# A change to a kernel

A Trainium2 kernel in raw Bass. Each change is traced through the code before it is run; then its result is given, and at the end why.

## The inputs

From the reference program:

~~~python
kernel_name = 'mk_xattn_ffn_d2_seqx_r8_c8d6c7'
~~~

The reference program's inputs, by name, type and shape:

~~~text
x: float32 [8, 256, 128]
ctx_1024: float32 [8, 64, 128]
mask_Bx1x1xS2_ik0: int32 [8, 1, 1, 64]
mask_1x1xSxS2_ik0: int32 [1, 1, 256, 64]
L0_xattn_Wq: float32 [128, 128]
L0_xattn_Wk: float32 [128, 128]
L0_xattn_Wv: float32 [128, 128]
L0_xattn_Wp: float32 [128, 128]
L0_xattn_bp: float32 [128]
L0_ffn_Wg: float32 [128, 16]
L0_ffn_bg: float32 [16]
L0_ffn_bias: float32 [16]
L0_ffn_W1: float32 [16, 128, 256]
L0_ffn_b1: float32 [16, 256]
L0_ffn_W2: float32 [16, 256, 128]
L0_ffn_b2: float32 [16, 128]
L1_xattn_Wq: float32 [128, 128]
L1_xattn_bq: float32 [128]
L1_xattn_Wk: float32 [128, 128]
L1_xattn_bk: float32 [128]
L1_xattn_Wv: float32 [128, 128]
L1_xattn_bv: float32 [128]
L1_ffn_Wg: float32 [128, 8]
L1_ffn_W1: float32 [8, 128, 512]
L1_ffn_b1: float32 [8, 512]
L1_ffn_W2: float32 [8, 512, 128]
L1_ffn_b2: float32 [8, 128]
~~~

## The kernel

This version passes the check below. Parts that the changes do not touch are left out, as marked.

~~~python
from contextlib import ExitStack
import concourse.bass as bass
from concourse import mybir
ALU = mybir.AluOpType
ACT = mybir.ActivationFunctionType
AX = mybir.AxisListType
F32 = mybir.dt.float32
BF16 = mybir.dt.bfloat16
I32 = mybir.dt.int32
U32 = mybir.dt.uint32
P = 128
B, S, D = 8, 256, 128
S2 = 64
H, DH = 16, 8
TOK = B * S
NT = TOK // P
QT = S // P
NC = H // 2
# ... lines 19 to 23 left out
KR = NP * 2 * DH
MASK = 2.0 ** 100
E0N, F0 = 16, 256
UP0 = TOK
REG0 = 2 * TOK + P
PAD0 = E0N * REG0
U = 8
NB0 = 2 * TOK // P + E0N
E1N, F1, CAP = 8, 512, 256
UP1 = 2 * CAP
REG1 = 3 * CAP
ROW = D + 1
# ... lines 36 to 38 left out
def tensors(nc, ctx):
    m = Named()
    def sb(name, shape, dt=F32):
        return ctx.enter_context(nc.sbuf_tensor(name, shape, dt))
    m.ident = sb("ident", [P, P])
    m.identb = sb("identb", [P, P], BF16)
    m.upper = sb("upper", [P, P], BF16)
    m.upperf = sb("upperf", [P, P])
    m.onesb = sb("onesb", [P, P], BF16)
    m.sel = sb("sel", [80, NC, P], BF16)
    m.hmask = sb("hmask", [KR, 2])
    m.iota_e = sb("iota_e", [P, E0N])
# ... lines 51 to 57 stand in the diff
    m.wp = sb("wp", [P, P])
    m.bp = sb("bp", [P, P])
    m.bq = sb("bq", [P, 1])
    m.bk = sb("bk", [P, 1])
    m.bv = sb("bv", [P, P])
    m.wg0 = sb("wg0", [P, E0N])
    m.bg0 = sb("bg0", [P, 2, E0N])
    m.bgs = sb("bgs", [P, E0N])
    m.wg1 = sb("wg1", [P, E1N])
    m.w1_0 = sb("w1_0", [P, E0N * F0])
    m.w2_0 = sb("w2_0", [P, 2, E0N * D])
    m.b1_0 = sb("b1_0", [P, E0N, 2])
    m.b2_0 = sb("b2_0", [P, E0N * D])
    m.b1_1 = sb("b1_1", [P, E1N, 4])
    m.x = sb("x", [P, NT, D])
    m.ctxr = sb("ctxr", [P, 4, P])
    m.ctxT = sb("ctxT", [P, 512])
# ... lines 75 to 77 left out
    m.krep = sb("krep", [KR, NC, B, S2], BF16)
    m.mi = sb("mi", [P, 2, S2], I32)
# ... lines 80 to 85 stand in the diff
    m.st = sb("st", [P, 2, 2, QT, 6])
    m.mv = sb("mv", [P, 2, 2, QT, 2])
# ... lines 88 to 103 left out
    m.pT = sb("pT", [P, NC, S])
# ... lines 105 to 123 left out
    m.wa = sb("wa", [P, NT, E1N])
    m.wb = sb("wb", [P, NT])
# ... lines 126 to 138 stand in the diff
    m.xb = sb("xb", [P, 8, ROW])
    m.xbT = sb("xbT", [P, 2, S])
    m.hb = sb("hb", [P, 2, F0])
    m.hT = sb("hT", [P, 2, 4 * S])
# ... lines 143 to 145 left out
    m.ps = [ctx.enter_context(nc.psum_tensor(f"ps{i}", [P, 512], F32)) for i in range(8)]
    m.w1_1 = m.w1_0[:, :].rearrange("p (e f) -> p e f", e=E1N)
    m.w2_1 = m.w2_0[:, :, :].rearrange("p g (e d) -> p (g e d)", e=E0N).rearrange("p (e g d) -> p e g d", e=E1N, g=4)
# ... lines 149 to 161 stand in the diff
        m = tensors(nc, ctx)
        xs0 = nc.dram_tensor("xs0", [PAD0 + P, ROW], F32).ap()
        xs1 = nc.dram_tensor("xs1", [E1N * REG1, ROW], F32).ap()
        ys = [nc.dram_tensor(f"ys{L}", [2 * TOK, D], F32).ap() for L in (0, 1)]
        PA, PT_, PO, PM, PJ, PG = m.ps[0:2], m.ps[2:4], m.ps[4], m.ps[5], m.ps[6], m.ps[7]
        sem = Named()
        sem.in_q = ctx.enter_context(nc.semaphore("in_q"))
        sem.in_l1 = ctx.enter_context(nc.semaphore("in_l1"))
        sem.in_small = ctx.enter_context(nc.semaphore("in_small"))
        sem.zero_ok = ctx.enter_context(nc.semaphore("zero_ok"))
# ... lines 172 to 180 stand in the diff
        sem.in_ffn = ctx.enter_context(nc.semaphore("in_ffn"))
        sem.in_w1 = ctx.enter_context(nc.semaphore("in_w1"))
        sem.filled = ctx.enter_context(nc.semaphore("filled"))
        sem.v_step = ctx.enter_context(nc.semaphore("v_step"))
        sem.a_step = ctx.enter_context(nc.semaphore("a_step"))
        sem.g_step = ctx.enter_context(nc.semaphore("g_step"))
        sem.ctx_ps = ctx.enter_context(nc.semaphore("ctx_ps"))
        sem.ctx_ok = ctx.enter_context(nc.semaphore("ctx_ok"))
        sem.k_ps = ctx.enter_context(nc.semaphore("k_ps"))
        sem.k_split = ctx.enter_context(nc.semaphore("k_split"))
        sem.krep_in = ctx.enter_context(nc.semaphore("krep_in"))
        sem.kst_ok = ctx.enter_context(nc.semaphore("kst_ok"))
        sem.v_ps = ctx.enter_context(nc.semaphore("v_ps"))
        sem.v_ok = ctx.enter_context(nc.semaphore("v_ok"))
        sem.sub_ps = ctx.enter_context(nc.semaphore("sub_ps"))
        sem.keep_ok = ctx.enter_context(nc.semaphore("keep_ok"))
        sem.live_ps = ctx.enter_context(nc.semaphore("live_ps"))
        sem.live_ok = ctx.enter_context(nc.semaphore("live_ok"))
        sem.var1 = ctx.enter_context(nc.semaphore("var1"))
        sem.guess1 = ctx.enter_context(nc.semaphore("guess1"))
        sem.xn_ok = ctx.enter_context(nc.semaphore("xn_ok"))
        sem.xn_ps = ctx.enter_context(nc.semaphore("xn_ps"))
        sem.xnT_ok = ctx.enter_context(nc.semaphore("xnT_ok"))
        sem.q_ps = ctx.enter_context(nc.semaphore("q_ps"))
        sem.qf_ok = ctx.enter_context(nc.semaphore("qf_ok"))
        sem.qh_ok = ctx.enter_context(nc.semaphore("qh_ok"))
        sem.qr_ok = ctx.enter_context(nc.semaphore("qr_ok"))
        sem.qm_ok = ctx.enter_context(nc.semaphore("qm_ok"))
        sem.ql_ok = ctx.enter_context(nc.semaphore("ql_ok"))
        sem.a_ps = ctx.enter_context(nc.semaphore("a_ps"))
        sem.mx_ok = ctx.enter_context(nc.semaphore("mx_ok"))
        sem.mx_ps = ctx.enter_context(nc.semaphore("mx_ps"))
        sem.rm_ok = ctx.enter_context(nc.semaphore("rm_ok"))
        sem.t_ps = ctx.enter_context(nc.semaphore("t_ps"))
        sem.pT_ok = ctx.enter_context(nc.semaphore("pT_ok"))
        sem.o_ps = ctx.enter_context(nc.semaphore("o_ps"))
        sem.oT_ok = ctx.enter_context(nc.semaphore("oT_ok"))
        sem.on_ps = ctx.enter_context(nc.semaphore("on_ps"))
        sem.att_ok = ctx.enter_context(nc.semaphore("att_ok"))
        sem.at_ps = ctx.enter_context(nc.semaphore("at_ps"))
        sem.attT_ok = ctx.enter_context(nc.semaphore("attT_ok"))
        sem.pj_ps = ctx.enter_context(nc.semaphore("pj_ps"))
        sem.x1_ok = ctx.enter_context(nc.semaphore("x1_ok"))
        sem.var2 = ctx.enter_context(nc.semaphore("var2"))
        sem.guess2 = ctx.enter_context(nc.semaphore("guess2"))
        sem.xl_ok = ctx.enter_context(nc.semaphore("xl_ok"))
        sem.xl2_ok = ctx.enter_context(nc.semaphore("xl2_ok"))
        sem.xl_ps = ctx.enter_context(nc.semaphore("xl_ps"))
        sem.xlT_ok = ctx.enter_context(nc.semaphore("xlT_ok"))
        sem.lg_ps = ctx.enter_context(nc.semaphore("lg_ps"))
        sem.lg_ok = ctx.enter_context(nc.semaphore("lg_ok"))
        sem.oh_ok = ctx.enter_context(nc.semaphore("oh_ok"))
        sem.rank_ps = ctx.enter_context(nc.semaphore("rank_ps"))
        sem.slot_ok = ctx.enter_context(nc.semaphore("slot_ok"))
        sem.cnt_ps = ctx.enter_context(nc.semaphore("cnt_ps"))
        sem.gate_d = ctx.enter_context(nc.semaphore("gate_d"))
        sem.gate_e = ctx.enter_context(nc.semaphore("gate_e"))
        sem.gate_ok = ctx.enter_context(nc.semaphore("gate_ok"))
        sem.table_ok = ctx.enter_context(nc.semaphore("table_ok"))
        sem.pad_ok = ctx.enter_context(nc.semaphore("pad_ok"))
        sem.padded = ctx.enter_context(nc.semaphore("padded"))
        sem.mbc_ok = ctx.enter_context(nc.semaphore("mbc_ok"))
        sem.bx_ps = ctx.enter_context(nc.semaphore("bx_ps"))
        sem.bxT_ok = ctx.enter_context(nc.semaphore("bxT_ok"))
        sem.place_ok = ctx.enter_context(nc.semaphore("place_ok"))
        sem.bh_ps = ctx.enter_context(nc.semaphore("bh_ps"))
        sem.bw_ok = ctx.enter_context(nc.semaphore("bw_ok"))
        sem.bh_ok = ctx.enter_context(nc.semaphore("bh_ok"))
        sem.by_ps = ctx.enter_context(nc.semaphore("by_ps"))
        sem.by_ok = ctx.enter_context(nc.semaphore("by_ok"))
        sem.ex_ps = ctx.enter_context(nc.semaphore("ex_ps"))
        sem.exT_ok = ctx.enter_context(nc.semaphore("exT_ok"))
        sem.eh_ps = ctx.enter_context(nc.semaphore("eh_ps"))
        sem.ehT_ok = ctx.enter_context(nc.semaphore("ehT_ok"))
        sem.ey_ps = ctx.enter_context(nc.semaphore("ey_ps"))
        sem.ey_ok = ctx.enter_context(nc.semaphore("ey_ok"))
        sem.eb_in = ctx.enter_context(nc.semaphore("eb_in"))
        sem.xo_ok = ctx.enter_context(nc.semaphore("xo_ok"))
        sem.stored = ctx.enter_context(nc.semaphore("stored"))
# ... lines 260 to 265 left out
        wq, wk, wv, vb = m.wq, m.wk, m.wv, m.vb
        EN = [E0N, E1N]
        block = ctx.enter_context(nc.Block())
        def wait(eng, which, value):
            if not isinstance(value, int) or value > 0:
                eng.wait_ge(which, value)
        def eight(engine, table, j, top):
# ... lines 273 to 278 stand in the diff
                    if 0 <= i + lead < B:
                        stage(L, i + lead, *more)
        def store(sp, b):
            sp.wait_ge(sem.xo_ok, b + 1)
            sp.dma_start(out.rearrange("b s d -> (b s) d")[b * S:(b + 1) * S, :].rearrange("(t p) d -> p t d", p=P),
# ... lines 284 to 298 stand in the diff
                                 (m.w2_0[:, 0, EE * D:(EE + 2) * D].rearrange("p (e d) -> p e d", e=2), a["L0_ffn_W2"][E, 0:P, :].rearrange("e f d -> f e d")),
                                 (m.w2_0[:, 1, EE * D:(EE + 2) * D].rearrange("p (e d) -> p e d", e=2), a["L0_ffn_W2"][E, P:2 * P, :].rearrange("e f d -> f e d")),
                                 (m.b2_0[:, EE * D:(EE + 2) * D], a["L0_ffn_b2"][E].rearrange("e d -> (e d)").partition_broadcast(P))):
# ... lines 302 to 308 stand in the diff
                             m.padrow[:]).then_inc(sem.filled, 16)
# ... lines 310 to 313 left out
            def k_rows(L):
                for i, part in enumerate(K_PART):
                    sp.wait_ge(sem.k_split, 3 * L + part + 1)
                    if i == 0 and L == 1:
                        sp.wait_ge(sem.kst_ok, 1)
                    sp.dma_start(m.krep[16 * i:16 * i + 16, :, :, :].rearrange("r c b k -> r c (b k)"),
# ... lines 320 to 325 stand in the diff
                if n >= 3:
                    sp.wait_ge(sem.t_ps, 4 * (n - 2))
                for i, part in enumerate(Q_PART):
                    sp.wait_ge(ready[part], n + 1)
                    sp.dma_start(m.qst[16 * i:16 * i + 16, n % 3, :, :], src[part][:, n % 2, :]).then_inc(qst_in[n % 3], 16)
            def back_rows(L, b):
                n = B * L + b
                if b == 0:
                    for done in back[L]:
                        sp.wait_ge(done, 16 * (NB0 if L == 0 else 2 * E1N) // len(back[L]))
                if n >= 2:
                    sp.wait_ge(sem.mbc_ok, n - 1)
                for k in range(2):
                    sp.dma_start(m.yl[:, n % 2, k, :, :],
# ... lines 340 to 353 stand in the diff
            sp.wait_ge(sem.padded, 16 * E0N)
            sp.wait_ge(sem.filled, 16 * (1 + E1N + 4))
            def load_block(j, u, wait):
# ... lines 357 to 361 left out
                sp.dma_start(m.xb[:, u, :], xs0[bass.ds(r, P), :]).then_inc(xb_in[u], 16)
# ... lines 363 to 365 left out
            sp.wait_ge(sem.by_ok, NB0)
# ... lines 367 to 374 left out
            sp.wait_ge(sem.table_ok, 2)
            for done in sent[1]:
                sp.wait_ge(done, 16 * NT)
            for e in range(E1N):
# ... lines 379 to 381 left out
                for h in range(2):
                    sp.dma_start(m.xb[:, 2 * (e % 4) + h, :], xs1[bass.ds(r + h * P, P), :]).then_inc(xb_in[e % 4], 16)
# ... lines 384 to 388 left out
            sp.wait_ge(sem.stored, 16 * B)
# ... lines 390 to 424 stand in the diff
                    pe.wait_ge(read[bank][0], read[bank][1])
            def xn_transpose(L, b):
# ... lines 427 to 430 left out
                for t in range(QT):
                    i = pe.transpose(PM[:, t * P:(t + 1) * P], m.xn[:, n % 2, t, :], m.ident[:])
                i.then_inc(sem.xn_ps, 1)
# ... lines 434 to 440 stand in the diff
                mm(PJ[:, 0:S], wq[L][:], m.xnT[:, n % 2, :]).then_inc(sem.q_ps, 1)
# ... lines 442 to 455 left out
                i.then_inc(sem.a_ps, 1)
# ... lines 457 to 462 stand in the diff
                    i = pe.transpose(PG[:, :].bitcast(BF16)[64:64 + H, S + t * P:S + (t + 1) * P], m.mx[:, n % 2, t, :], m.identb[:])
                i.then_inc(sem.mx_ps, 1)
            def scores_T(L, b, u):
# ... lines 466 to 471 stand in the diff
                    o = PT_[u % 2][:, c * S:(c + 1) * S]
                    mm(o, m.sel[:, 2 * u + c, :], m.rm[:, n % 2, :], start=(c == 0), stop=False, skip_group_check=True)
                    i = mm(o, m.kst[:, b, 2 * u + c, :, :], m.qst[:, n % 3, 2 * u + c, :], start=False, stop=True,
                           skip_group_check=True)
# ... lines 476 to 483 stand in the diff
                for c in range(NC):
# ... lines 485 to 505 left out
                read["PJ"] = (sem.x1_ok, b + 1)
# ... lines 507 to 521 left out
                read["PG"] = (sem.oh_ok, n + 1)
# ... lines 523 to 526 left out
            def ranks(L, b):
# ... lines 528 to 530 left out
                read["PG"] = (sem.slot_ok, n + 1)
# ... lines 532 to 536 left out
                mm(o[1], m.onesb[:], m.s1[:, n % 2, :, 0:EN[L]], start=False, stop=True, skip_group_check=True).then_inc(sem.rank_ps, 1)
            def counts(L):
                pe.wait_ge(sem.slot_ok, B * (L + 1))
                mm(PG[:, 0:2 * EN[L]], m.onesb[:], m.s2[:, (B - 1) % 3, :, 0:EN[L]]).then_inc(sem.cnt_ps, 1)
            def order(L):
                o = [(xn_transpose, 2), (scores_T, 0, 0), (scores_T, 0, 1), (q_product, 2)]
                if L == 0:
                    o += [(att_transpose, -1), (scores, 1, 0), (ranks, -2), (scores_T, 0, 2), (project, -1)]
                else:
# ... lines 546 to 555 stand in the diff
                    pe.wait_ge(xb_in[u], (s - u) * (16 // U) + 16)
                    pe.transpose(m.ps[u % 2][:, 0:P], m.xb[:, u, 0:D], m.ident[:]).then_inc(sem.bx_ps, 1)
# ... lines 558 to 617 left out
        def _(dve):
            done = [0]
            def then(i):
                done[0] += 1
                i.then_inc(sem.v_step, 1)
                dve.wait_ge(sem.v_step, done[0])
            tt, ts, stt, copy = dve.tensor_tensor, dve.tensor_scalar, dve.scalar_tensor_tensor, dve.tensor_copy
            dve.memset(m.onesb[:], 1.0)
# ... lines 626 to 635 stand in the diff
                    dve.wait_ge(sem.t_ps, 4 * B)
# ... lines 637 to 639 left out
            def split_keys(L):
                if L == 1:
                    dve.wait_ge(sem.in_l1, 16 * 6)
                    dve.wait_ge(sem.krep_in, 16 * NP)
                dve.wait_ge(sem.k_ps, L + 1)
                then(ts(m.kf[:], [PA[1], PT_[0]][L][:], m.bk[:, 0:1] if L else 0.0, None, ALU.add))
                copy(m.kh[:], m.kf[:]).then_inc(sem.k_split, 1)
                dve.wait_ge(sem.k_split, 3 * L + 1)
                then(tt(m.kr[:], m.kf[:], m.kh[:], ALU.subtract))
                copy(m.km[:], m.kr[:]).then_inc(sem.k_split, 1)
                dve.wait_ge(sem.k_split, 3 * L + 2)
                tt(m.kl[:], m.kr[:], m.km[:], ALU.subtract).then_inc(sem.k_split, 1)
            def split_values(L):
                if L == 1:
                    dve.wait_ge(sem.in_l1, 16 * 6)
                for g in range(2):
# ... lines 656 to 662 stand in the diff
                        else:
# ... lines 664 to 686 stand in the diff
                    i = dve.bn_stats(st[:, n % 2, t, :], m.x[:, 2 * b + t, :])
# ... lines 688 to 691 left out
                ts(ve[:, n % 2, :], mv[:, n % 2, :, 1], EPS, None, ALU.add).then_inc(ready, 1)
# ... lines 693 to 710 left out
            def statistics1(L, b):
                if L == 0:
# ... lines 713 to 720 stand in the diff
                root(0, n, sem.guess1)
# ... lines 722 to 726 left out
            def q_biased(L, b):
                n = B * L + b
                dve.wait_ge(sem.q_ps, n + 1)
                stt(m.qf[:, n % 2, :], PJ[:, 0:S], m.bq[:, 0:1], m.live[:, b, :], ALU.add, ALU.mult).then_inc(sem.qf_ok, 1)
            def q_rest(L, b):
                n = B * L + b
                dve.wait_ge(sem.qh_ok, n + 1)
                src = m.qf[:, n % 2, :] if L else PJ[:, 0:S]
# ... lines 735 to 757 left out
            def residual(L, b):
                n = B * L + b
                x = m.x[:, 2 * b:2 * b + 2, :]
                if L == 0:
                    dve.wait_ge(sem.pj_ps, b + 1)
                    dve.wait_ge(sem.xp_ok, b + 1)
                    add = PJ[:, 0:S].rearrange("p (t d) -> p t d", t=QT)
                else:
                    dve.wait_ge(sem.att_ok, n + 1)
                    add = m.att[:, n % 2, :, :, :].rearrange("p (t c) h d -> p t (c h d)", t=QT)
# ... lines 768 to 783 left out
            def choose(L, b):
                n, E = B * L + b, EN[L]
                dve.wait_ge(sem.lg_ps, n + 1)
                lg, src = m.lg[:, 2 * b:2 * b + 2, 0:E], PG[:, 0:2 * E].rearrange("p (t e) -> p t e", t=QT)
# ... lines 788 to 799 left out
            def places(L, b):
                n, E = B * L + b, EN[L]
# ... lines 802 to 810 left out
                dst = m.slot[:, 2 * b:2 * b + 2, :]
# ... lines 812 to 817 left out
            def gates(L):
                v0, v1 = m.v8[:, :, 0], m.v8[:, :, 1]
                w0, w1 = m.wt[:, 0, :], m.wt[:, 1, :]
                if L == 1:
                    tt(m.wa[:], m.lg[:, :, 0:E1N], m.v8[:, :, 0:1].broadcast_to([P, NT, E1N]), ALU.subtract)
                tt(m.wd[:], v1, v0, ALU.subtract).then_inc(sem.gate_d, 1)
                dve.wait_ge(sem.gate_e, L + 1)
                if L == 0:
                    then(ts(m.wb[:], m.wc[:], 1.0, None, ALU.add))
                    then(dve.reciprocal(w0, m.wb[:]))
                    then(tt(w1, m.wc[:], w0, ALU.mult))
                else:
                    then(dve.tensor_reduce(m.wb[:], m.wa[:], AX.X, ALU.add))
                    then(dve.reciprocal(m.we[:], m.wb[:]))
                    then(tt(m.wc[:], m.wc[:], m.we[:], ALU.mult))
                    then(stt(m.wb[:], m.we[:], 1e-9, m.wc[:], ALU.add, ALU.add))
                    then(dve.reciprocal(m.wd[:], m.wb[:]))
                    tt(w0, m.we[:], m.wd[:], ALU.mult)
                    then(tt(w1, m.wc[:], m.wd[:], ALU.mult))
# ... lines 837 to 885 stand in the diff
                        expert.extend(eight(mybir.EngineType.DVE, m.blk_e, s, E0N - 1))
                    wait(dve, sem.bh_ps, s - 1)
                    copy(m.w1b[:, u % 2, :], m.w1_0[:, bass.ds(expert[s] * F0, F0)]).then_inc(sem.bw_ok, 1)
                    dve.wait_ge(sem.bx_ps, s + 1)
                    copy(m.place[:, s:s + 1], m.xb[:, u, D:ROW].bitcast(I32)).then_inc(sem.place_ok, 1)
                if first <= 2 <= last:
# ... lines 892 to 895 left out
                    dve.tensor_tensor(m.yb[:, v, :], m.ps[6 + (u - 2) % 2][:, 0:D],
                                      m.b2_0[:, bass.ds(e * D, D)], ALU.add).then_inc(sem.by_ok, 1)
            dve.wait_ge(sem.in_ffn, 16 * 4 * B)
            dve.wait_ge(sem.table_ok, 1)
# ... lines 900 to 908 stand in the diff
                if e >= 4:
# ... lines 910 to 917 left out
        def _(act):
            fn = act.activation
            def copy(o, i):
                return fn(o, i, ACT.Copy)
# ... lines 922 to 966 left out
            def attT(L, b):
                act.wait_ge(sem.at_ps, b + 1)
                wait(act, sem.pj_ps, b - 1)
                copy(m.attT[:, b % 2, :], PM[:, 0:S]).then_inc(sem.attT_ok, 1)
            def xlT(L, b):
# ... lines 972 to 974 left out
                copy(m.xlT[:, n % 2, :], PM[:, 0:S]).then_inc(sem.xlT_ok, 1)
            def order(L):
                return [(xnT, 2), (weights, 0, 0), (weights, 0, 1), (q_high, 2)] + ([(attT, -1)] if L == 0 else []) + [
                    (q_middle, 2), (guess1, 3), (weights, 0, 2), (weights, 0, 3), (guess2, -1), (sums, 0), (xlT, -1), (maxima, 1)]
            def gates(L):
                act.wait_ge(sem.gate_d, L + 1)
                if L == 1:
# ... lines 982 to 1005 stand in the diff
                    act.wait_ge(sem.bx_ps, s + 1)
                    wait(act, sem.bh_ps, s - 1)
                    copy(m.xbT[:, u % 2, 0:P], m.ps[u % 2][:, 0:P]).then_inc(sem.bxT_ok, 1)
# ... lines 1009 to 1018 left out
            act.wait_ge(sem.table_ok, 1)
# ... lines 1020 to 1039 left out
        def _(pool):
# ... lines 1041 to 1067 left out
            i.then_inc(sem.vb_ok, 1)
            pool.wait_ge(sem.vb_ok, 1)
            pool.memset(m.zero, 0.0).then_inc(sem.zero_ok, 1)
            pool.wait_ge(sem.keep_ok, 1)
            pool.wait_ge(sem.sub_ok, 1)
# ... lines 1073 to 1084 stand in the diff
                x = m.x[:, 2 * b:2 * b + 2, :]
                pool.tensor_tensor(x, x, m.bp[:].unsqueeze(1).broadcast_to([P, QT, D]), ALU.add).then_inc(sem.xp_ok, 1)
# ... lines 1087 to 1103 left out
def constants():
    import numpy as np
    sel = np.zeros((80, NC, 2, S2), np.float32)
# ... lines 1107 to 1111 left out
    hmask = np.zeros((KR, 2), np.float32)
    for r in range(KR):
        hmask[r, r % 16 // DH] = 1.0
    ids = (p[:, None, None] + P * np.arange(NT)[None, :, None] + TOK * np.arange(2)[None, None, :]).astype(np.int32)
    side = np.zeros((P, 3, QT, 2), np.float32)
# ... lines 1117 to 1120 left out
    pad.view(np.int32)[:, :, D] = SKIP
    return {"c_ident": np.eye(P, dtype=np.float32), "c_upper": np.triu(np.ones((P, P), np.float32), 1),
# ... lines 1123 to 1129 stand in the diff
    from concourse.bass_utils import run_bass_kernel_spmd
    nc = bacc.Bacc("TRN2", target_bir_lowering=False, num_devices=1)
# ... lines 1132 to 1134 left out
    for L in (0, 1):
# ... lines 1136 to 1150 left out
~~~

## The check

Each version is built for the chip and then run in the instruction-level simulator with its race detector on. The run must end, and the outputs must be finite and agree with the reference within bounds. A version can fail by a data race, a semaphore race, a deadlock, NaN or inf, wrong values, a read of memory that it has not written, or a refusal by the build. The simulator fills memory that was never written with NaN and refuses most reads of bytes that still belong to an earlier tile.

## Change 1, to the kernel above

~~~diff
--- before.py
+++ after.py
@@ -51,7 +51,7 @@
     m.ids = sb("ids", [P, NT, 2], I32)
     m.side = sb("side", [P, 3, QT, 2])
     m.padrow = sb("padrow", [P, 2 * ROW])
-    m.grid = sb("grid", [1, NB0, E0N])
+    m.number = sb("number", [P, 1])
     m.wq, m.wk, m.wv = ([sb(f"{w}{L}", [P, P]) for L in (0, 1)] for w in ("wq", "wk", "wv"))
     m.vb = [sb(f"vb{L}", [P, B, NC, 32]) for L in (0, 1)]
     m.kst = sb("kst", [KR, B, NC, 2, S2], BF16)
@@ -80,6 +80,7 @@
     m.mf = sb("mf", [P, 2, S2])
     m.pi = sb("pi", [S2, B], I32)
     m.pf = sb("pf", [S2, B])
+    m.keep = sb("keep", [S2, B, S], BF16)
     m.subT = sb("subT", [S2, S])
     m.live = sb("live", [P, B, S], BF16)
     m.mb = sb("mb", [S2, B, S], BF16)
@@ -126,13 +127,13 @@
     m.wc = sb("wc", [P, NT])
     m.wd = sb("wd", [P, NT])
     m.we = sb("we", [P, NT])
-    m.cnt = sb("cnt", [1, 2, E0N])
-    m.tb = sb("tb", [1, 8, E0N])
-    m.be = sb("be", [1, NB0])
-    m.br = sb("br", [1, NB0])
-    m.bs = sb("bs", [1, NB0])
-    m.tot = sb("tot", [1, E0N], I32)
-    m.toi = sb("toi", [1, E0N], I32)
+    m.cnt = sb("cnt", [P, 2, E0N])
+    m.tb = sb("tb", [P, 10, E0N])
+    m.be = sb("be", [P, 2])
+    m.br = sb("br", [P, 2])
+    m.bs = sb("bs", [P, 2])
+    m.tot = sb("tot", [P, E0N], I32)
+    m.toi = sb("toi", [P, E0N], I32)
     m.blk_e = sb("blk_e", [1, NB0], I32)
     m.blk_r = sb("blk_r", [1, NB0], I32)
     m.pad_r = sb("pad_r", [1, E0N], I32)
@@ -149,13 +150,10 @@
     m.b2_1 = m.b2_0[:, 0:E1N * D]
     m.yl = m.hT[:, 0, :].rearrange("p (n k t d) -> p n k t d", n=2, k=2, t=QT)
     m.zero = m.hT[:, 0, :]
-    m.keep = m.hT[0:S2, 1, :].bitcast(BF16).rearrange("p (b q) -> p b q", b=B)
     m.kf = m.xbT[:, :, :].rearrange("p n q -> p (n q)")
     m.kr = m.hb[:, :, :].rearrange("p n q -> p (n q)")
     m.self32 = m.pT[0:80, 0:4, :].rearrange("p c q -> p (c q)")
     m.ctxD = m.pT[:, 4:8, :].rearrange("p c q -> p (c q)").rearrange("p (b k) -> p b k", b=B)
-    m.tc = m.pT[0:1, 0:3, :].rearrange("p c q -> p (c q)").rearrange("p (j e) -> p j e", e=E0N)
-    m.td = m.pT[0:1, 3:6, :].rearrange("p c q -> p (c q)").rearrange("p (j e) -> p j e", e=E0N)
     return m
 def mixture_kernel(nc, a, out):
     with ExitStack() as ctx:
@@ -172,9 +170,12 @@
         sem.vb_ok = ctx.enter_context(nc.semaphore("vb_ok"))
         sem.sub_ok = ctx.enter_context(nc.semaphore("sub_ok"))
         sem.xp_ok = ctx.enter_context(nc.semaphore("xp_ok"))
-        sem.mb_ok = ctx.enter_context(nc.semaphore("mb_ok"))
         sem.v0_ok = ctx.enter_context(nc.semaphore("v0_ok"))
-        sem.mb0_ok = ctx.enter_context(nc.semaphore("mb0_ok"))
+        sem.row_ok = ctx.enter_context(nc.semaphore("row_ok"))
+        sem.row_ps = ctx.enter_context(nc.semaphore("row_ps"))
+        sem.sel_ok = ctx.enter_context(nc.semaphore("sel_ok"))
+        sem.ctxD_ok = ctx.enter_context(nc.semaphore("ctxD_ok"))
+        sem.in_place = ctx.enter_context(nc.semaphore("in_place"))
         sem.in_const = ctx.enter_context(nc.semaphore("in_const"))
         sem.in_ctx = ctx.enter_context(nc.semaphore("in_ctx"))
         sem.in_mask = ctx.enter_context(nc.semaphore("in_mask"))
@@ -273,6 +274,9 @@
             return nc.values_load_multi_w_load_instructions(
                 table[0:1, j:j + 8], engines=[engine], min_val=0, max_val=top,
                 skip_runtime_bounds_check_because="table() bounds them")[1]
+        def pads(eng, engine, e):
+            for r in eight(engine, m.pad_r, e, PAD0):
+                eng.dma_start(xs0[bass.ds(r, P), :], m.padrow[:, 0:ROW]).then_inc(sem.padded, 16)
         def steps(L, order, first=-3, end=B + 2):
             for i in range(first, end):
                 for stage, lead, *more in order:
@@ -284,15 +288,16 @@
                          m.x[:, 2 * b:2 * b + 2, :]).then_inc(sem.stored, 16)
         @block.sync
         def _(sp):
-            for dst, src in ((m.ident[:], a["c_ident"]),
-                             (m.ctxr[:], a["ctx_1024"].rearrange("b k d -> (b k) d").rearrange("(t p) d -> p t d", p=P)),
-                             (wk[0][:], a["L0_xattn_Wk"]), (wv[0][:], a["L0_xattn_Wv"])):
-                sp.dma_start(dst, src).then_inc(sem.in_ctx, 16)
             def load_x(g):
                 sp.dma_start(m.x[:, 4 * g:4 * g + 4, :], a["x"].rearrange("b s d -> (b s) d")[2 * g * S:2 * (g + 1) * S, :]
                              .rearrange("(t p) d -> p t d", p=P)).then_inc(in_x[g], 16)
+            for dst, src in ((m.ident[:], a["c_ident"]),
+                             (m.ctxr[:], a["ctx_1024"].rearrange("b k d -> (b k) d").rearrange("(t p) d -> p t d", p=P)),
+                             (wk[0][:], a["L0_xattn_Wk"])):
+                sp.dma_start(dst, src).then_inc(sem.in_ctx, 16)
             load_x(0)
             sp.dma_start(wq[0][:], a["L0_xattn_Wq"]).then_inc(sem.in_q, 16)
+            sp.dma_start(wv[0][:], a["L0_xattn_Wv"]).then_inc(sem.in_q, 16)
             def ffn_weights(L, b):
                 E, EE = slice(2 * b, 2 * b + 2), 2 * b
                 for dst, src in ((m.w1_0[:, EE * F0:(EE + 2) * F0].rearrange("p (e f) -> p e f", e=2), a["L0_ffn_W1"][E].rearrange("e d f -> d e f")),
@@ -302,7 +307,7 @@
                     sp.dma_start(dst, src).then_inc(sem.in_ffn, 16)
             def fill(L, b):
                 if b == 0:
-                    sp.wait_ge(sem.in_const, 16 * 8)
+                    sp.wait_ge(sem.in_place, 16 * 5)
                     sp.wait_ge(sem.zero_ok, 1)
                     sp.dma_start(xs0[PAD0:PAD0 + P, :], m.padrow[:, 0:ROW]).then_inc(sem.filled, 16)
                 sp.dma_start(xs1[b * REG1 + CAP:b * REG1 + 2 * CAP, :].rearrange("(p r) d -> p (r d)", r=2),
@@ -320,6 +325,9 @@
                                  [m.kh, m.km, m.kl][part][:, :]).then_inc(sem.krep_in, 16)
             k_rows(0)
             load_x(1)
+            for dst, src in ((m.ids[:], a["c_ids"]), (m.side[:], a["c_side"]), (m.padrow[:], a["c_pad"]),
+                             (m.iota_e[:], a["c_iota"]), (m.number[:], a["c_number"])):
+                sp.dma_start(dst, src).then_inc(sem.in_place, 16)
             def q_rows(L, b):
                 n = B * L + b
                 src, ready = [m.qh, m.qm, m.ql], [sem.qh_ok, sem.qm_ok, sem.ql_ok]
@@ -340,14 +348,21 @@
                                  ys[L][k * TOK + b * S:k * TOK + (b + 1) * S, :].rearrange("(t p) d -> p t d", p=P)
                                  ).then_inc(yl_in[n % 2], 16)
             steps(0, [(q_rows, 2)], end=-1)
+            for dst, src in ((wk[1][:], a["L1_xattn_Wk"]), (wv[1][:], a["L1_xattn_Wv"]), (m.bk[:], a["L1_xattn_bk"]),
+                             (m.bv[:], a["L1_xattn_bv"].partition_broadcast(P)), (m.bq[:], a["L1_xattn_bq"]), (wq[1][:], a["L1_xattn_Wq"])):
+                sp.dma_start(dst, src).then_inc(sem.in_l1, 16)
+            for dst, src in ((m.bp[:], a["L0_xattn_bp"].partition_broadcast(P)), (m.wp[:], a["L0_xattn_Wp"]),
+                             (m.wg0[:], a["L0_ffn_Wg"]), (m.bg0[:, 0, :], a["L0_ffn_bg"].partition_broadcast(P)),
+                             (m.bg0[:, 1, :], a["L0_ffn_bias"].partition_broadcast(P)), (m.wg1[:], a["L1_ffn_Wg"]),
+                             (m.b1_1[:], a["c_b1T"]), (m.b1_0[:], a["c_b1T0"])):
+                sp.dma_start(dst, src).then_inc(sem.in_small, 16)
+            load_x(2)
+            steps(0, [(q_rows, 2)], first=-1, end=0)
             k_rows(1)
-            load_x(2)
             load_x(3)
-            steps(0, [(q_rows, 2), (ffn_weights, 0), (fill, 0)], first=-1)
+            steps(0, [(q_rows, 2), (ffn_weights, 0), (fill, 0)], first=0)
             sp.wait_ge(sem.pad_ok, 1)
-            for e in range(E0N):
-                r = sp.value_load(m.pad_r[0:1, e:e + 1], min_val=0, max_val=PAD0)
-                sp.dma_start(xs0[bass.ds(r, P), :], m.padrow[:, 0:ROW]).then_inc(sem.padded, 16)
+            pads(sp, mybir.EngineType.SP, 0)
             sp.wait_ge(sem.table_ok, 1)
             for done in sent[0]:
                 sp.wait_ge(done, 16 * NT)
@@ -390,35 +405,38 @@
         @block.tensor
         def _(pe):
             mm = pe.matmul
-            pe.wait_ge(sem.in_ctx, 16 * 4)
+            pe.wait_ge(sem.in_ctx, 16 * 3)
             for t in range(4):
                 i = pe.transpose(PA[0][:, t * P:(t + 1) * P], m.ctxr[:, t, :], m.ident[:])
             i.then_inc(sem.ctx_ps, 1)
             pe.wait_ge(sem.ctx_ok, 1)
             mm(PA[1][:, :], wk[0][:], m.ctxT[:]).then_inc(sem.k_ps, 1)
-            for L in (0, 1):
-                if L == 1:
-                    pe.wait_ge(sem.in_l1, 16 * 6)
-                for g in range(2):
-                    if L == 1:
-                        pe.wait_ge(sem.v_ok, g + 1)
-                    for b in range(4):
-                        i = mm(PT_[g][:, b * P:(b + 1) * P], m.ctxD[:, 4 * g + b, :], wv[L][:])
-                    i.then_inc(sem.v_ps, 1)
+            pe.wait_ge(sem.in_q, 32)
+            pe.wait_ge(sem.ctxD_ok, 1)
+            for g in range(2):
+                for b in range(4):
+                    i = mm(PT_[g][:, b * P:(b + 1) * P], m.ctxD[:, 4 * g + b, :], wv[0][:])
+                i.then_inc(sem.v_ps, 1)
             pe.wait_ge(sem.keep_ok, 1)
             for t in range(2):
                 i = pe.transpose(PG[0:S2, t * P:(t + 1) * P], m.mf[:, t, :], m.ident[:])
             i.then_inc(sem.sub_ps, 1)
-            def masks_and_keys():
-                pe.wait_ge(sem.k_split, 1)
+            def second_keys():
+                pe.wait_ge(sem.in_l1, 16 * 6)
+                pe.wait_ge(sem.v_ok, 2)
+                mm(PT_[0][:, :], wk[1][:], m.ctxT[:]).then_inc(sem.k_ps, 1)
+                for g in range(2):
+                    for b in range(4):
+                        i = mm([PT_[1], PO][g][:, b * P:(b + 1) * P], m.ctxD[:, 4 * g + b, :], wv[1][:])
+                    i.then_inc(sem.v_ps, 1)
+            def live_keys():
                 pe.wait_ge(sem.keep_ok, 2)
-                pe.wait_ge(sem.qr_ok, 1)
                 for g in range(4):
-                    mm([PA[0], PA[1], PO, PJ][g][:], m.onesb[0:S2, :], m.keep[:, 2 * g:2 * g + 2, :]).then_inc(sem.live_ps, 1)
-                pe.wait_ge(sem.v_ok, 4)
-                mm(PT_[0][:, :], wk[1][:], m.ctxT[:]).then_inc(sem.k_ps, 1)
-                pe.wait_ge(sem.live_ok, 4)
-                pe.wait_ge(sem.k_split, 4)
+                    mm([PA[0], PA[1], PT_[0], PT_[1]][g][:], m.onesb[0:S2, :], m.keep[:, 2 * g:2 * g + 2, :]).then_inc(sem.live_ps, 1)
+            def block_rows():
+                pe.wait_ge(sem.row_ok, 1)
+                mm(PG[0:1, 0:NB0], m.be[0:NB0, 0:1], m.ident[0:NB0, 0:NB0])
+                mm(PG[0:1, NB0:2 * NB0], m.br[0:NB0, 1:2], m.ident[0:NB0, 0:NB0]).then_inc(sem.row_ps, 1)
             read = {"PM": None, "PJ": None, "PG": (sem.sub_ok, 1)}
             def after_read(bank):
                 if read[bank]:
@@ -434,7 +452,7 @@
             def q_product(L, b):
                 n = B * L + b
                 if n == 0:
-                    pe.wait_ge(sem.in_q, 16)
+                    pe.wait_ge(sem.in_q, 32)
                 pe.wait_ge(sem.xnT_ok, n + 1)
                 after_read("PJ")
                 read["PJ"] = (sem.qr_ok, n + 1)
@@ -457,6 +475,7 @@
             def max_transpose(L, b):
                 n = B * L + b
                 pe.wait_ge(sem.mx_ok, 4 * n + 4)
+                pe.wait_ge(sem.sel_ok, 1)
                 after_read("PG")
                 read["PG"] = (sem.rm_ok, n + 1)
                 for t in range(QT):
@@ -466,6 +485,11 @@
                 n = B * L + b
                 if u == 0:
                     pe.wait_ge(sem.rm_ok, n + 1)
+                if n == 0 and u < 2:
+                    if u == 0:
+                        pe.wait_ge(sem.k_split, 4)
+                    else:
+                        pe.wait_ge(sem.v_ok, 3)
                 if 4 * n + u >= 2:
                     pe.wait_ge(sem.pT_ok, 4 * n + u - 1)
                 for c in range(2):
@@ -476,8 +500,8 @@
                 i.then_inc(sem.t_ps, 1)
             def values(L, b):
                 n = B * L + b
-                if n == 0 or n == B:
-                    pe.wait_ge(sem.v_ok, 2 * L + 2)
+                if n == 0:
+                    pe.wait_ge(sem.v_ok, 4)
                 pe.wait_ge(sem.pT_ok, 4 * n + 4)
                 if n >= 1:
                     pe.wait_ge(sem.att_ok, n)
@@ -546,10 +570,13 @@
                     o += [(scores, 1, 0), (ranks, -2), (scores_T, 0, 2)]
                 return o + [(scores, 1, 1), (scores_T, 0, 3), (scores, 1, 2), (scores, 1, 3), (values, 0),
                             (xl_transpose, -1), (max_transpose, 1), (o_transpose, 0), (router, -1)]
-            steps(0, order(0), end=-1)
-            masks_and_keys()
-            steps(0, order(0), first=-1)
+            steps(0, order(0), end=0)
+            second_keys()
+            steps(0, order(0), first=0)
             counts(0)
+            live_keys()
+            block_rows()
+            pe.wait_ge(sem.live_ok, 4)
             def block_step(s, u, first=0, last=2):
                 if first <= 0:
                     wait(pe, sem.bxT_ok, s - 1)
@@ -626,10 +653,7 @@
             dve.memset(m.rm[:], 0.0)
             dve.memset(m.s2[:], 0.0)
             dve.wait_ge(sem.ctx_ps, 1)
-            copy(m.ctxT[:], PA[0][:])
-            for h in range(2):
-                i = copy(m.ctxD.rearrange("p b (h k) -> p b h k", h=2)[:, :, h, :], PA[0][:].rearrange("p (b k) -> p b k", b=B))
-            i.then_inc(sem.ctx_ok, 1)
+            copy(m.ctxT[:], PA[0][:]).then_inc(sem.ctx_ok, 1)
             def keys(L):
                 dve.wait_ge(sem.krep_in, 16 * NP * (L + 1))
                 if L == 1:
@@ -656,7 +680,7 @@
                     dve.wait_ge(sem.v_ps, 2 * L + g + 1)
                     for h in range(2):
                         rows = slice(64 * h, 64 * h + 64)
-                        src = PT_[g][rows, :].rearrange("p (b c h d) -> p b c h d", b=4, c=NC, h=2)[:, :, :, h, :]
+                        src = [PT_[0], PT_[1], PT_[1], PO][2 * L + g][rows, :].rearrange("p (b c h d) -> p b c h d", b=4, c=NC, h=2)[:, :, :, h, :]
                         dst = vb[L][rows, 4 * g:4 * g + 4, :, 8 * h:8 * h + 8]
                         if L == 0:
                             i = copy(dst, src)
@@ -664,23 +688,11 @@
                             bv = m.bv[rows, :].rearrange("p (c h d) -> p c h d", c=NC, h=2)[:, :, h, :]
                             i = tt(dst, src, bv.unsqueeze(1).broadcast_to([64, 4, NC, DH]), ALU.add)
                     i.then_inc(sem.v_ok, 1)
-            def constants_and_live():
-                dve.wait_ge(sem.in_const, 16 * 8)
-                copy(m.identb[:], m.ident[:])
-                copy(m.upper[:], m.upperf[:])
+            def live_queries():
                 for g in range(4):
                     dve.wait_ge(sem.live_ps, g + 1)
-                    ts(m.live[:, 2 * g:2 * g + 2, :], [PA[0], PA[1], PO, PJ][g][:].rearrange("p (b q) -> p b q", b=2), 1.0, None,
+                    ts(m.live[:, 2 * g:2 * g + 2, :], [PA[0], PA[1], PT_[0], PT_[1]][g][:].rearrange("p (b q) -> p b q", b=2), 1.0, None,
                        ALU.min).then_inc(sem.live_ok, 1)
-            split_keys(0)
-            dve.wait_ge(sem.vb_ok, 1)
-            split_values(0)
-            dve.wait_ge(sem.in_mask, 32)
-            ts(m.pf[:], m.pi[:], 0.0, None, ALU.not_equal)
-            ts(m.mf[:], m.mi[:], 0.0, None, ALU.not_equal).then_inc(sem.keep_ok, 1)
-            dve.wait_ge(sem.in_const, 16 * 8)
-            copy(m.sel[:].rearrange("p c k -> p (c k)"), m.self32[:])
-            split_values(1)
             def statistics(v, n, b, ready):
                 st, mv, ve = m.st[:, v], m.mv[:, v], m.ve[:, v]
                 for t in range(QT):
@@ -713,8 +725,6 @@
                     dve.wait_ge(in_x[b // 2], 16)
                 if L == 1:
                     combine(0, b)
-                    if b == 0:
-                        dve.wait_ge(sem.mb_ok, 1)
                 statistics(0, B * L + b, b, sem.var1)
             def normal1(L, b):
                 n = B * L + b
@@ -837,49 +847,62 @@
             def table(L):
                 dve.wait_ge(sem.cnt_ps, L + 1)
                 E = EN[L]
-                then(copy(m.cnt[0:1, :, 0:E], PG[0:1, 0:2 * E].rearrange("p (k e) -> p k e", k=2)))
-                c0, c1, ie = m.cnt[0:1, 0, 0:E], m.cnt[0:1, 1, 0:E], m.iota_e[0:1, 0:E]
-                r = [m.tb[0:1, i, 0:E] for i in range(8)]
+                R = slice(0, NB0)
+                then(copy(m.cnt[R, :, 0:E], PG[R, 0:2 * E].rearrange("p (k e) -> p k e", k=2)))
+                c0, c1, ie = m.cnt[R, 0, 0:E], m.cnt[R, 1, 0:E], m.iota_e[R, 0:E]
+                r = [m.tb[R, i, 0:E] for i in range(10)]
                 if L == 1:
-                    then(ts(r[0], c0, float(CAP), float(CAP), ALU.min, ALU.add))
-                    stt(m.blk_r[0:1, 0:E], ie, float(REG1), r[0], ALU.mult, ALU.add).then_inc(sem.table_ok, 1)
+                    then(ts(r[0][0:1], c0[0:1], float(CAP), float(CAP), ALU.min, ALU.add))
+                    stt(m.blk_r[0:1, 0:E], ie[0:1], float(REG1), r[0][0:1], ALU.mult, ALU.add).then_inc(sem.table_ok, 1)
                     return
                 then(ts(r[0], c0, float(UP0), None, ALU.add))
-                stt(m.pad_r[0:1, :], ie, float(REG0), r[0], ALU.mult, ALU.add).then_inc(sem.pad_ok, 1)
-                then(stt(m.toi[:], c0, float(P - 1), c1, ALU.add, ALU.add))
-                then(ts(m.tot[:], m.toi[:], 7, None, ALU.logical_shift_right))
-                then(copy(r[1], m.tot[:]))
-                then(dve.memset(r[2], 1.0))
+                stt(m.pad_r[0:1, :], ie[0:1], float(REG0), r[0][0:1], ALU.mult, ALU.add).then_inc(sem.pad_ok, 1)
+                dve.memset(r[2], 1.0)
+                then(stt(m.toi[R, :], c0, float(P - 1), c1, ALU.add, ALU.add))
+                stt(r[5], ie, float(REG0), c1, ALU.mult, ALU.subtract)
+                then(ts(m.tot[R, :], m.toi[R, :], 7, None, ALU.logical_shift_right))
+                then(copy(r[1], m.tot[R, :]))
                 then(dve.tensor_tensor_scan(r[3], r[2], r[1], 0.0, ALU.mult, ALU.add))
+                ts(r[7], r[3], m.number[R, 0:1], None, ALU.is_le)
                 then(tt(r[4], r[3], r[1], ALU.subtract))
-                then(stt(r[5], ie, float(REG0), c1, ALU.mult, ALU.subtract))
+                dve.tensor_reduce(m.be[R, 0:1], r[7], AX.X, ALU.add)
                 then(stt(r[6], r[4], float(-P), r[5], ALU.mult, ALU.add))
-                over = [1, NB0, E0N]
-                then(tt(m.tc[:], r[3].unsqueeze(1).broadcast_to(over), m.grid[:], ALU.is_le))
-                then(dve.tensor_reduce(m.be[:], m.tc[:], AX.X, ALU.add))
-                then(tt(m.tc[:], m.be[:].unsqueeze(2).broadcast_to(over), ie.unsqueeze(1).broadcast_to(over), ALU.is_equal))
-                then(tt(m.td[:], m.tc[:], r[6].unsqueeze(1).broadcast_to(over), ALU.mult))
-                then(dve.tensor_reduce(m.br[:], m.td[:], AX.X, ALU.add))
-                then(stt(m.bs[:], m.grid[:, :, 0], float(P), m.br[:], ALU.mult, ALU.add))
-                then(ts(m.br[:], m.be[:], float(E0N), 1e8, ALU.is_ge, ALU.mult))
-                then(stt(m.bs[:], m.bs[:], float(UP0), m.br[:], ALU.add, ALU.add))
-                then(ts(m.blk_r[:, 0:NB0], m.bs[:], float(PAD0), None, ALU.min))
-                ts(m.blk_e[:, 0:NB0], m.be[:], float(E0N - 1), None, ALU.min).then_inc(sem.table_ok, 1)
+                ts(m.br[R, 0:1], m.be[R, 0:1], float(E0N), 1e8, ALU.is_ge, ALU.mult)
+                then(stt(r[8], ie, m.be[R, 0:1], r[6], ALU.is_equal, ALU.mult))
+                then(dve.tensor_reduce(m.bs[R, 0:1], r[8], AX.X, ALU.add))
+                then(stt(m.bs[R, 1:2], m.number[R, :], float(P), m.bs[R, 0:1], ALU.mult, ALU.add))
+                stt(m.br[R, 1:2], m.bs[R, 1:2], float(UP0), m.br[R, 0:1], ALU.add, ALU.add).then_inc(sem.row_ok, 1)
+                dve.wait_ge(sem.row_ps, 1)
+                ts(m.blk_r[:, 0:NB0], PG[0:1, NB0:2 * NB0], float(PAD0), None, ALU.min)
+                ts(m.blk_e[:, 0:NB0], PG[0:1, 0:NB0], float(E0N - 1), None, ALU.min).then_inc(sem.table_ok, 1)
             def order(L):
                 return [(normalise, -1), (statistics1, 3), (choose, -2)] + ([(q_biased, 2)] if L == 1 else []) + [
                     (q_rest, 2), (maximum, 1, 0), (q_low, 2), (residual, -1), (maximum, 1, 1), (places, -2), (maximum, 1, 2),
                     (normal2, -1), (maximum, 1, 3), (normal1, 3)]
+            dve.wait_ge(sem.in_mask, 32)
+            ts(m.pf[:], m.pi[:], 0.0, None, ALU.not_equal)
+            ts(m.mf[:], m.mi[:], 0.0, None, ALU.not_equal).then_inc(sem.keep_ok, 1)
+            split_keys(0)
             steps(0, order(0), end=-1)
-            constants_and_live()
+            dve.wait_ge(sem.vb_ok, 1)
+            split_values(0)
+            dve.wait_ge(sem.in_const, 16 * 3)
             keys(0)
+            copy(m.identb[:], m.ident[:])
+            copy(m.upper[:], m.upperf[:])
+            copy(m.sel[:].rearrange("p c k -> p (c k)"), m.self32[:]).then_inc(sem.sel_ok, 1)
+            steps(0, order(0), first=-1, end=0)
             split_keys(1)
+            split_values(1)
             dve.wait_ge(sem.in_small, 16 * 8)
+            dve.wait_ge(sem.in_place, 16 * 5)
             tt(m.bgs[:], m.bg0[:, 0, :], m.bg0[:, 1, :], ALU.add)
-            steps(0, order(0), first=-1)
-            gates(0)
+            steps(0, order(0), first=0)
             table(0)
             dve.memset(m.s2[:, 2, :, :], 0.0)
             keys(1)
+            gates(0)
+            live_queries()
             def block_step(s, u, first=0, last=2):
                 if first <= 0:
                     if s % 8 == 0:
@@ -900,9 +923,11 @@
             expert = []
             for s in range(NB0 + 2):
                 block_step(s, s % U, first=max(0, s - NB0 + 1), last=s)
+            dve.wait_ge(sem.live_ok, 4)
+            then(stt(m.mb[:], m.keep[:], 1.0, m.live[0:S2, :, :], ALU.subtract, ALU.mult))
             steps(1, order(1))
+            table(1)
             gates(1)
-            table(1)
             dve.wait_ge(sem.in_w1, 16 * (2 * E1N + 1))
             for e in range(E1N):
                 dve.wait_ge(sem.ey_ps, e + 1)
@@ -982,24 +1007,19 @@
                     fn(m.wa[:], m.wa[:], ACT.Exp)
                 fn(m.wc[:], m.wd[:], ACT.Exp).then_inc(sem.gate_e, 1)
             act.preload_act_table_set("natural_log_exp_and_others")
-            for dst, src in ((m.upperf[:], a["c_upper"]), (m.self32[:], a["c_sel"]), (m.hmask[:], a["c_hmask"]),
-                             (m.iota_e[:], a["c_iota"]), (m.ids[:], a["c_ids"]), (m.side[:], a["c_side"]),
-                             (m.padrow[:], a["c_pad"]), (m.grid[:], a["c_grid"])):
+            for dst, src in ((m.self32[:], a["c_sel"]), (m.hmask[:], a["c_hmask"]), (m.upperf[:], a["c_upper"])):
                 act.dma_start(dst, src).then_inc(sem.in_const, 16)
             act.dma_start(m.mi[:], a["mask_1x1xSxS2_ik0"].rearrange("a b q k -> (a b q) k").rearrange("(t p) k -> p t k", p=P)).then_inc(sem.in_mask, 16)
             act.dma_start(m.pi[:], a["mask_Bx1x1xS2_ik0"]).then_inc(sem.in_mask, 16)
-            for dst, src in ((wv[1][:], a["L1_xattn_Wv"]), (wk[1][:], a["L1_xattn_Wk"]), (wq[1][:], a["L1_xattn_Wq"]),
-                             (m.bk[:], a["L1_xattn_bk"]), (m.bq[:], a["L1_xattn_bq"]),
-                             (m.bv[:], a["L1_xattn_bv"].partition_broadcast(P))):
-                act.dma_start(dst, src).then_inc(sem.in_l1, 16)
-            for dst, src in ((m.wp[:], a["L0_xattn_Wp"]), (m.bp[:], a["L0_xattn_bp"].partition_broadcast(P)),
-                             (m.wg0[:], a["L0_ffn_Wg"]), (m.bg0[:, 0, :], a["L0_ffn_bg"].partition_broadcast(P)),
-                             (m.bg0[:, 1, :], a["L0_ffn_bias"].partition_broadcast(P)), (m.wg1[:], a["L1_ffn_Wg"]),
-                             (m.b1_1[:], a["c_b1T"]), (m.b1_0[:], a["c_b1T0"])):
-                act.dma_start(dst, src).then_inc(sem.in_small, 16)
+            act.wait_ge(sem.ctx_ok, 1)
+            for h in range(2):
+                i = copy(m.ctxD.rearrange("p b (h k) -> p b h k", h=2)[:, :, h, :], m.ctxT[:].rearrange("p (b k) -> p b k", b=B))
+            i.then_inc(sem.ctxD_ok, 1)
             act.wait_ge(sem.sub_ps, 1)
             copy(m.subT[:], PG[0:S2, 0:S]).then_inc(sem.sub_ok, 1)
             steps(0, order(0))
+            act.wait_ge(sem.pad_ok, 1)
+            pads(act, mybir.EngineType.Activation, 8)
             gates(0)
             def block_step(s, u, first=0, last=1):
                 if first <= 0:
@@ -1073,12 +1093,7 @@
             for b in range(B):
                 i = pool.tensor_scalar(m.keep[:, b, :], m.subT[:], m.pf[:, b:b + 1], None, ALU.mult)
             i.then_inc(sem.keep_ok, 1)
-            pool.wait_ge(sem.live_ok, 4)
-            pool.wait_ge(sem.keep_ok, 2)
-            pool.tensor_scalar(m.keep[:], m.keep[:], -1.0, None, ALU.add).then_inc(sem.mb0_ok, 1)
-            pool.wait_ge(sem.mb0_ok, 1)
-            pool.tensor_tensor(m.mb[:], m.keep[:], m.live[0:S2, :, :], ALU.mult).then_inc(sem.mb_ok, 1)
-            pool.wait_ge(sem.in_const, 16 * 8)
+            pool.wait_ge(sem.in_place, 16 * 5)
             pool.wait_ge(sem.in_small, 16 * 8)
             def add_bias(b):
                 pool.wait_ge(sem.xn_ok, b + 1)
@@ -1123,7 +1138,7 @@
             "c_sel": sel.reshape(80, NC * P), "c_hmask": hmask,
             "c_iota": np.tile(np.arange(E0N, dtype=np.float32), (P, 1)), "c_ids": ids, "c_side": side,
             "c_pad": pad.reshape(P, 2 * ROW),
-            "c_grid": np.tile(np.arange(NB0, dtype=np.float32)[:, None], (1, 1, E0N)).reshape(1, NB0, E0N)}
+            "c_number": p.astype(np.float32).reshape(P, 1)}
 def kernel(**inputs):
     import numpy as np
     import concourse.bacc as bacc
~~~

### Trace

1. Hunks, in diff order.
 - tensors(): `grid` goes, and `number`, a real `keep`, wider `cnt/tb/be/br/bs/tot/toi` come in. `keep` leaves `hT`; `tc/td` leave `pT`.
 - Semaphores: `mb_ok`, `mb0_ok` go; `row_ok`, `row_ps`, `sel_ok`, `ctxD_ok`, `in_place` come.
 - `pads` is new and runs on SP (0..7) and ACT (8..15).
 - SP: `wv[0]` moves to `in_q`; place constants, `in_l1` and `in_small` move to SP.
 - PE: `second_keys`, `live_keys`, `block_rows`, with new waits in `max_transpose`, `scores_T`, `values`.
 - DVE: reordered prologue, `table` over 48 partitions, late `live_queries`, `mb`, and `table` before `gates`.
 - ACT: fewer loads, the `ctxD` copies, pads.
 - Pool: the `mb` work goes.
 - `c_number` replaces `c_grid`.

2. Space. `keep` adds 8*256*2 = 4096 B, `tb` 128 B; `grid` gives back 3072 B and `be/br/bs` 552 B. Net growth is near 0.6 KB; the total cannot be formed from the printed lines.

3. Counts of load waits. `in_ctx` has 3 loads, PE waits 48. `in_q` has 2, both PE waits are 32. `in_const` has 3, DVE waits 48. `in_place` has 5, and SP, DVE and Pool wait 80. `in_l1` has 6 and `in_small` 8, as waited. Any wait in left-out lines cannot be judged.

4. Does moving `in_small` behind `steps(0, [(q_rows, 2)], end=-1)` form a cycle? At i=-2 SP runs q_rows(0,0), which needs qh, qm and ql of block 0. DVE `steps(0, order(0), end=-1)` runs statistics and normal1 for b=0,1 and q_rest/q_low for b=0. None of the printed lines in that chain needs Pool, which stands at `in_small`. ACT reaches its steps after `ctxD_ok` and `sub_ps`; PE gives `sub_ps` after `in_q`, `ctxD_ok` and `keep_ok` 1, and DVE gives `keep_ok` before `split_keys(0)`. The chain runs forward.

5. Next meeting point. DVE i=-1 runs maximum for b=0, needing PE scores, which need qst from q_rows(0,0) and keys(0); DVE issued keys(0) just before. PE `steps(0, order(0), end=0)` ends with max_transpose(0): `mx_ok` 4 and `sel_ok` 1, both given by DVE without needing second_keys. Then second_keys waits `in_l1` 96 and `v_ok` 2 (split_values(0), done). DVE split_keys(1) waits `k_ps` 2, then gives `k_split` 4. SP issues q_rows b=1 before k_rows(1), so it blocks nobody. At i=0 scores_T u=0 needs `k_split` 4 and u=1 `v_ok` 3; both come from DVE lines before `in_small`. No wait closes a loop.

6. PSUM in second_keys. PT_[0] takes the keys, PT_[1] and PO the values; `v_ok` 2 shows DVE has read layer 0 from PT_. Who overwrites them? u=0 writes PT_[0] after `k_split` 4, and the `kf` read is closed by `then` before that increment. u=1 writes PT_[1] after `v_ok` 3. values(0) waits `v_ok` 4 before PO. The list `[PT_[0], PT_[1], PT_[1], PO][2 * L + g]` picks the same banks.

7. Aliases in `pT`. `self32` is pT[0:80,0:4] and `ctxD` is pT[:,4:8]. Could ACT weights overwrite them early? Weights follow `t_ps`, scores_T(0) follows `rm_ok`, that follows max_transpose, which waits `sel_ok`, attached to the self32 read. The ctxD reads in second_keys precede every scores_T on PE, whose matmuls complete in program order. `ctxD` is written by ACT from `ctxT` after `ctx_ok`, and PE waits `ctxD_ok`.

8. live_keys writes PA and PT_ after layer 0. ACT's reads of PT_ are covered by `pe.wait_ge(sem.pT_ok, 4 * n + 4)` at n=7; the DVE scores reads are covered by `mx_ok` 32, and `slot_ok` 8 sits later on DVE's FIFO queue. `keep_ok` 2 covers Pool's writes. Operands are [64,128] and [64,512], one bank each.

9. table(0), NB0 = 32+16 = 48. onesb makes every row of PG hold the counts, so rows 0..47 are valid. r[7] is r[3] <= number, j on partition j, and be is its row sum: the former result. r[5], written without `then`, precedes the `then` on tot; DVE is strict FIFO, so that completion covers it before r[6]. be is followed by `then` of r[6] before it is read; br[:,0] by `then` of r[8]. r[8], bs and br[:,1] reproduce the old formula. Unmatched rows have be=16, hence 1e8, clipped to PAD0 = 16*4224 = 67584.

10. block_rows: lhsT [48,1] and rhs ident [48,48] give [1,48] twice in PG, columns 0..47 and 48..95. Does the second start harm the first? The Trainium skill's PSUM page states `first_mm` clears bits, not data, so row one stays. All 48 entries are written; every product is with 0 or 1. PE waits `row_ok`, DVE `row_ps`; PE touches PG again only after `live_ok` 4. DVE writes int32 to SBUF, a legal output.

11. Order at the end of layer 0. PE: counts, live_keys, block_rows, wait live_ok. DVE: table, keys(1) (t_ps 32, krep_in), gates(0), live_queries. ACT: `pad_ok`, pads, gates(0). gates(0) on DVE needs ACT's `gate_e`; ACT needs only `pad_ok` and `gate_d`. This drains.

12. pads. Eight per engine, 16 DMAs, 256 increments, equal to `16 * E0N`. ACT reads `padrow` behind `pad_ok`, and DVE had waited `in_place` 80. Rows e*REG0+UP0+c0 for 128 rows stay in region e, apart from the fill at PAD0 and, by the r[5] layout, from the token rows.

13. `mb`. DVE computes it after the blocks with `then`. DVE learned of Pool's `keep` through PE's `live_ps`; live is its own, with `live_ok` 4. Layer 1 consumers on PE depend on xn and q values that DVE issues after this `then`, so the removed `mb_ok` wait is replaced by order. Nothing overwrites `keep` now that it has left `hT`. The printed use of `live`, q_biased, is ordered only for L=1.

14. table(1) before gates(1): the sliced `r[0][0:1]` keeps partition 0, and the `w*` tiles are disjoint from `tb`. ACT's gates(1) still waits `gate_d` 2. In live reads of `bgs`, DVE waits `in_small` before step 0, and choose(0) comes at i=2.

15. Weighing. No fault followed from the printed lines. The riskiest access is scores_T writing PT_[0]/PT_[1] over the second keys and values, closed by `pe.wait_ge(sem.k_split, 4)` and `pe.wait_ge(sem.v_ok, 3)`. What remains is left-out lines, chiefly any unseen wait on the old load counts. The forecast is that the version passes.

Verdict before the run: it passes the check (chance of passing: 85 in 100).

### Result

The version passed the check.

## Why change 1 passed

A near version failed with a data race:

~~~text
PsumBankConflict: PSUM bank conflict (core 0): Activation READ(ps2) and the earlier DVE READ(ps2) both use PSUM bank 2, partitions 0-31, and nothing orders them: the earlier instruction is DVE instruction #396 and engine Activation is only synchronized with DVE instructions through #390.
Prior Instruction I-4756 : DVE TensorScalarPtr wait:S[live_ps]>=3 out=[dt.bfloat16@live_set+1024:[[2048, 128], [1, 512]]] in=[dt.float32@ps2_set:[[512, 128], [1, 512]], 1] op0=AluOpType.min reverse0=False op1=AluOpType.bypass reverse1=False apply_transpose=False is_tensor_scalar_addr=False is_scalar_tensor_tensor=False is_tensor_tensor_scan=False negate_second_output=False  update:S[live_ok]++1
[cut]
~~~

From that version to this one:

~~~diff
--- before.py
+++ after.py
@@ -1022,6 +1022,4 @@
             pads(act, mybir.EngineType.Activation, 8)
             gates(0)
-            steps(0, order(0))
-            gates(0)
             def block_step(s, u, first=0, last=1):
                 if first <= 0:
~~~

The weak spot is the reuse of PT_[0] and PT_[1], layer 0's score banks, for `live_keys`, which `live_queries` then reads on DVE.

One side is closed by `pe.wait_ge(sem.pT_ok, 4 * n + 4)`. At n=7 this waits for 32, so ACT's layer-0 weights are done before PE reaches `live_keys`, and DVE reads only after `live_ps`. The other side is closed by `pe.wait_ge(sem.live_ok, 4)`: after `block_rows`, which writes only PG, PE starts no product until DVE has read all four banks. The other side holds only if ACT runs `steps(0, order(0))` once, so that its next PT_ read can only follow a product that PE issues after that wait; the lines of that read are left out.

The near version ran `steps(0, order(0))` and `gates(0)` a second time after the pads. Its semaphore thresholds for layer 0 were already met, so nothing held ACT back. The message shows Activation reading ps2, which is PT_[0], against DVE's `TensorScalarPtr` waiting `live_ps` >= 3, which is the third read of `live_queries`. ACT was synchronized only through DVE #390, and that read is #396. The ACT instruction is likely a replayed `weights` stage; its body is left out and the message does not name it.

The deciding rule comes from the message, and the Trainium skill's PSUM page agrees: two engines reading one bank and quadrant at once collide.

On a chip. No chip run of this version is shown, and a pass in the simulator leaves that open.

The trace in hindsight. The forecast was right. Step 8 closed one side, which the near version keeps as well: `pT_ok` 32 at n=7 covers ACT's PT_ reads before `live_keys` writes there. Step 11 lists ACT's tail as `pad_ok`, pads, `gates(0)`, which is what the near version broke. The trace never ties `live_ok` 4 to ACT's next PT_ read; step 10 uses it for PG only, and step 15 names an earlier PT_ reuse as riskiest.



Steps 6, 7 and 13 rest partly on left-out lines: the output of `values`, the `weights` body and the matmul that uses `mb`. The pass settles step 2's open space total and, in the simulator, step 3's doubt over unseen load waits.

To carry over. When a PSUM bank is reused for a product that another engine reads, check the wait that retires the old reader and the wait that holds back its next read. Also check that no engine replays a stage list whose semaphore thresholds are already met.
